# A change to a kernel

A Trainium2 kernel in raw Bass. Each change is traced through the code before it is run; then its result is given, and at the end why.

## The kernel

This version passes the check below. Parts that the changes do not touch are left out, as marked.

~~~python
from contextlib import ExitStack
import numpy as np
import concourse.bass as bass
from concourse import mybir
ALU = mybir.AluOpType
ACT = mybir.ActivationFunctionType
AX = mybir.AxisListType
F32 = mybir.dt.float32
F16 = mybir.dt.float16
I32 = mybir.dt.int32
U32 = mybir.dt.uint32
P = 128
HEADS, DH = 16, 32
LN_EPS, RMS_EPS = 1e-5, 1e-6
X_SCALE = 64.0
W_SCALE = 64.0
QK_SCALE = 16.0
V_SCALE = 64.0
P_LOG_SCALE = float(np.log(4096.0))
F_SCALE = 2.0
# ... lines 21 to 27 left out
    dist = np.where(u > a, -1e30, (u - a) * QK_SCALE * QK_SCALE).astype(np.float32)
    slope = (slopes / (QK_SCALE * QK_SCALE)).astype(np.float32)
    slope = np.append(slope, np.float32(0))
    slope = np.ascontiguousarray(np.broadcast_to(np.concatenate([slope, -slope]), (P, 2 * (HEADS + 1))))
# ... lines 32 to 64 left out
def gated_attention_ffn(nc, x, wqkv, bqkv, wo, bo, gu_packed, gu_scales, dn_packed, dn_scales,
                        dist_t, slope_t, col_t, ident_t, ident16_t, gates, out):
    B, S, D = x.shape
    KT = D // P
    TT = S // P
    F = gu_packed.shape[0] // 2
    FT = F // P
    GROUPS = HEADS * DH // P
    HPG = P // DH
    SUBS = TT // GROUPS
    FW = SUBS * P
    QK_SLOTS = 4
    PRE_SLOTS = QK_SLOTS + TT
# ... lines 78 to 89 left out
    SP = sum(SP_WIDTH)
# ... lines 91 to 115 left out
    with ExitStack() as ctx:
        def sb(name, shape, dt):
            return ctx.enter_context(nc.sbuf_tensor(name, shape, dt))
        def sem(name):
            return ctx.enter_context(nc.semaphore(name))
        wqkv_sb = sb("wqkv_sb", [P, 2, KT, 3 * D], F16)
        wo_sb = sb("wo_sb", [P, 2, KT, D], F16)
        wgu_sb = sb("wgu_sb", [P, 2, KT, 2 * F], F16)
        wdn_sb = sb("wdn_sb", [P, 2, FT, D], F16)
        xT = sb("xT", [P, 2, KT, S], F16)
        vals = sb("vals", [P, TT, HEADS * 2 * DH], F16)
        vals_v = vals[:, :, :].rearrange("p t (h c d) -> p t h c d", h=HEADS, c=2)
        xo = sb("xo", [P, TT, D], F32)
        QN, Q4, K4 = SP, SP + 2 * S, SP + 3 * S
        att = sb("att", [P, SP + 4 * S], F32)
        scores_of = [att[:, SP_AT[k % 4]:SP_AT[k % 4] + (i + 1) * P] for k, i in enumerate(TILE)]
        qk_nat = att[:, QN:Q4].bitcast(F16).rearrange("p (t c s) -> p t c s", t=2, c=2)
        q4 = att[:, Q4:K4].bitcast(F16).rearrange("p (n s) -> p n s", n=2)
        k4 = att[:, K4:K4 + S].bitcast(F16).rearrange("p (n s) -> p n s", n=2)
        x_buf = att[:, 0:TT * D].rearrange("p (t d) -> p t d", t=TT)
        xr = att[:, Q4:Q4 + 4 * D].rearrange("p (n d) -> p n d", n=4)
        hT = sb("hT", [P, 2, FT, FW], F16)
# ... lines 138 to 146 stand in the diff
        slope = sb("slope", [P, 2 * (HEADS + 1)], F32)
        slope_v = slope[:, :].rearrange("p (c h) -> p c h", c=2)
        gslope = sb("gslope", [P, 2, HPG + 1], F32)
        col = sb("col", [P, 16], F32)
        colb = sb("colb", [P, 8], F32)
        stats = sb("stats", [P, TT, 6], F32)
# ... lines 153 to 155 left out
        neghalf = sb("neghalf", [P, TT], F32)
# ... lines 157 to 160 left out
        ssq = sb("ssq", [P, SUBS], F32)
        rbase = sb("rbase", [P, SUBS], F32)
        rr = sb("rr", [P, SUBS], F32)
        longs = ctx.enter_context(nc.psum_tensor("longs", [P, 1024], F32))
        shorts = ctx.enter_context(nc.psum_tensor("shorts", [P, 512], F32))
        pt = [ctx.enter_context(nc.psum_tensor(f"pt{i}", [P, 512], F32)) for i in range(2)]
# ... lines 167 to 176 stand in the diff
        base_done = sem("base_done")
        rstd_done = sem("rstd_done")
        xn_done = sem("xn_done")
        slot_full = sem("slot_full")
# ... lines 181 to 216 left out
        block = ctx.enter_context(nc.Block())
# ... lines 218 to 222 left out
        def _(sp):
            def load_tokens(b):
                sp.dma_start(x_buf[:, :, :], x_t[:, bass.ds(b * TT, TT), :]).then_inc(x_in, 16)
            def stack_head(b, g, j):
                if j == 0:
                    hold(sp, "sp", qk_lo, (b * GROUPS + g) * 4 + (4 + C))
                hold(sp, "sp", slot_full, b * SB + g * STEPS + (PRE_SLOTS + (j - 1) * TT + C))
                rows = slice(DH * j, DH * j + DH)
                for quarter in range(4):
                    place = slice(DH * quarter, DH * quarter + DH)
                    sp.dma_start(q4[place, j % 2, :], qk_nat[rows, 0, quarter // 2, :]).then_inc(q4_in[j % 2], 16)
                    sp.dma_start(k4[place, j % 2, :], qk_nat[rows, 1, quarter % 2, :]).then_inc(q4_in[j % 2], 16)
            def store_gates(b, g, q):
                hold(sp, "sp", g_done, (b * GROUPS + g) * SUBS + (q + 1 + C))
                sp.dma_start(gates[bass.ds((b * TT + g * SUBS + q) * P, P), :], gst[:, :]).then_inc(g_out, 16)
            def row(b, last):
                hold(sp, "sp", out_free, b * TT + C)
                for j in range(HPG):
                    stack_head(b, 0, j)
                with sp.Fori(0, GROUPS - 1) as g:
                    stack_head(b, g + 1, 0)
                    store_gates(b, g, 0)
                    stack_head(b, g + 1, 1)
                    store_gates(b, g, 1)
                    stack_head(b, g + 1, 2)
                    stack_head(b, g + 1, 3)
                store_gates(b, GROUPS - 1, 0)
                hold(sp, "sp", slot_full, b * SB + (PRE_SLOTS + GROUPS * STEPS + C))
                hold(sp, "sp", unit_full, b * UB + (TT + GROUPS * G_UNITS + C))
                if not last:
                    load_tokens(b + 1)
                store_gates(b, GROUPS - 1, 1)
                hold(sp, "sp", g_out, b * (TT * 16) + (TT * 16 + 16))
                for n in range(TT):
                    sp.wait_ge(out_free, b * TT + (n - 3 + C))
# ... lines 258 to 264 stand in the diff
            sp.wait_ge(g_out, B * TT * 16 + 16)
            sp.wait_ge(out_free, B * TT + C)
        @block.gpsimd
        def _(pool):
            for s in (nm_done, o_norm, h_lo, rstd_done, rr_done, res, out_free):
                pool.sem_inc(s, C)
            def token_scales(b):
                pool.wait_ge(base_done, b + (1 + C))
                nc.gpsimd.tensor_tensor(rstd[:, :], base[:, :], neghalf[:, :], ALU.pow).then_inc(rstd_done, 1)
            def exponent_bias(gs, s, neg_slope):
                hold(pool, "pool", slot_free, gs + (s + 1 + C))
                nc.gpsimd.tensor_scalar(nm[:, s % 4:s % 4 + 1], mx[:, s % 4:s % 4 + 1], neg_slope, P_LOG_SCALE,
                                        ALU.mult, ALU.add).then_inc(nm_done, 1)
            def group(b, g, prev, more):
                gs = pool.snap(b * SB + g * STEPS + PRE_SLOTS)
                it = pool.snap(b * GROUPS + g)
                for s in range(STEPS + (0 if more else 3)):
# ... lines 282 to 285 left out
                    if kind == "ffn":
                        pool.wait_ge(h_hi, it * FT + (i + 1 + C))
                        nc.gpsimd.tensor_tensor(hT[:, 1, i, :], th[:, i % 2 * FW:(i % 2 + 1) * FW], hT[:, 0, i, :],
                                                ALU.subtract).then_inc(h_lo, 1)
# ... lines 290 to 294 left out
                    if s > TT and s % TT == 1 or prev and s == 1:
# ... lines 296 to 298 left out
                        nc.gpsimd.tensor_tensor(xo[:, :, bass.ds((g * HPG + j) * DH, DH)], ored[:, :, :],
                                                rsum[:, :].unsqueeze(2).broadcast_to([P, TT, DH]),
                                                ALU.mult).then_inc(o_norm, 1)
# ... lines 302 to 304 left out
            def row(b, last):
                exponent_bias(pool.snap(b * SB + PRE_SLOTS), 0, slope_v[:, 1, 0:1])
                pool.wait_ge(res, b * TT + C)
                group(b, 0, False, True)
                with pool.Fori(1, GROUPS - 1) as g:
                    group(b, g, True, True)
                group(b, GROUPS - 1, True, False)
                for n in range(TT):
                    if n == 4 and not last:
                        token_scales(b + 1)
                    pool.wait_ge(fin, b * 2 * TT + (2 * n + 2 + C))
                    nc.gpsimd.tensor_tensor(xr[:, n % 4, :], gr[:, n % 4, :], xr[:, n % 4, :], ALU.add).then_inc(res, 1)
                    pool.wait_ge(res, b * TT + (n + 1 + C))
                    pool.dma_start(out_rows[bass.ds(b * S + n * P, P), :], xr[:, n % 4, :]).then_inc(out_done[n % 2], 16)
                    if n >= 1:
# ... lines 320 to 325 stand in the diff
        @block.tensor
        def _(pe):
            for s in (slot_full, unit_full, unit_used, work_full):
                pe.sem_inc(s, C)
            def fill_transposes(u0, u, source, blocks):
                pe.wait_ge(unit_lo, u0 + (u - 1 + C))
                for i in range(blocks):
                    mm = nc.tensor.transpose(pt[u % 2][:, i * P:(i + 1) * P], source(i), ident[:, :])
                mm.then_inc(unit_full, 1)
            def products(dst, pairs, part=0, parts=1):
                terms = [(l[a], r[c]) for l, r in pairs for a, c in ((0, 0), (0, 1), (1, 0))]
                n = len(terms)
                for i in range(part * n // parts, (part + 1) * n // parts):
                    mm = nc.tensor.matmul(dst, *terms[i], start=(i == 0), stop=(i == n - 1))
                return mm
# ... lines 341 to 343 left out
            def scores(gs, it, s):
# ... lines 345 to 350 left out
                for c in range(0, width, 512):
                    e = min(c + 512, width)
                    mm = nc.tensor.matmul((shorts, longs)[s % 2][:, c:e], q4[:, j % 2, i * P:(i + 1) * P],
                                          k4[:, j % 2, c:e], start=True, stop=True)
                mm.then_inc(slot_full, 1)
            def group(b, g, prev, more):
# ... lines 357 to 365 left out
                def times_values(s):
# ... lines 367 to 370 left out
                    for n, u in enumerate(units_of(s)):
                        pe.wait_ge(unit_lo, gu + (u + 1 + C))
                        for q in range(min(4, i + 1 - 4 * n)):
                            t = 4 * n + q
                            for c in range(2):
                                mm = nc.tensor.matmul(
# ... lines 377 to 379 left out
                        mm.then_inc(unit_used, 1)
                def piece(n, kind, i, part, parts):
# ... lines 382 to 384 left out
                    if kind == "ffn":
                        c0 = part * F + i * P
                        mm = products(bank[:, part * FW:(part + 1) * FW], [
                            ([wgu_sb[:, c, k, c0:c0 + P] for c in range(2)],
                             [xT[:, c, k, bass.ds(g * FW, FW)] for c in range(2)]) for k in range(KT)])
                    elif kind == "y":
                        if part == 0 and i == 0:
                            pe.wait_ge(h_lo, it * FT + (FT + C))
                        mm = products(bank[:, :], [
                            ([hT[:, c, k, i * P:(i + 1) * P] for c in range(2)],
                             [wdn_sb[:, c, k, :] for c in range(2)]) for k in range(FT)], part, parts)
                    else:
                        mm = products(bank[:, :], qk_pairs(g + 1, i // 2, i % 2), part, parts)
                    if part == parts - 1:
                        mm.then_inc(work_full, 1)
                n = 0
                for s in range(STEPS if more else STEPS + 2):
# ... lines 402 to 407 left out
                        scores(gs, it, s + 2)
                    for kind, i, part, parts in PLAN[more][s]:
                        piece(n, kind, i, part, parts)
# ... lines 411 to 417 stand in the diff
                    pe.wait_ge(xn_done, b * TT + (t + 1 + C))
                    fill_transposes(un, t, lambda i: x_buf[:, t, i * P:(i + 1) * P], KT)
                pe.wait_ge(unit_lo, un + (TT + C))
                for r in range(PRE_SLOTS):
                    pe.wait_ge(slot_free, sl + (max(r - 2, 0) + C))
                    if r < QK_SLOTS:
                        mm = products(three[r % 3], qk_pairs(0, r // 2, r % 2))
                    else:
                        t = r - QK_SLOTS
                        mm = products(three[r % 3], [
# ... lines 428 to 433 stand in the diff
                for s in range(2):
                    scores(sl + PRE_SLOTS, b * GROUPS, s)
                hold(pe, "pe", slot_free, sl + (PRE_SLOTS + C))
                group(b, 0, False, True)
                with pe.Fori(1, GROUPS - 1) as g:
                    group(b, g, True, True)
                group(b, GROUPS - 1, True, False)
                def turn_output(n):
                    if n == 0:
                        pe.wait_ge(o_norm, b * HEADS + (HEADS + C))
                    fill_transposes(un, TT + GROUPS * G_UNITS + n, lambda i: xo[:, n, i * P:(i + 1) * P], KT)
                turn_output(0)
                for n in range(TT):
                    if n + 1 < TT:
                        turn_output(n + 1)
                    pe.wait_ge(slot_free, sl + (PRE_SLOTS + GROUPS * STEPS + max(n - 2, 0) + C))
                    pe.wait_ge(unit_lo, un + (TT + GROUPS * G_UNITS + n + 1 + C))
                    products(three[n % 3], [
                        ([pt_sb[:, n % 4, c, k * P:(k + 1) * P] for c in range(2)],
# ... lines 453 to 459 stand in the diff
        @block.scalar
        def _(act):
            for s in (unit_hi, v_hi, qk_f32, qk_hi, exp_done, th_done, h_hi, ss_done):
                act.sem_inc(s, C)
            def unit_to_hi(u0, u, dst, width, rows):
# ... lines 465 to 468 left out
                nc.scalar.copy(dst, src).then_inc(unit_hi, 1)
            def qk_in_f32(it, g, n, src, full, value):
# ... lines 471 to 473 left out
                nc.scalar.activation(tf[:, :], src, ACT.Identity, bias=colb[:, bass.ds(g + 4 * t, 1)],
                                     scale=col[:, bass.ds(g + 4 * t, 1)]).then_inc(qk_f32, 1)
            def qk_to_hi(it, n):
                act.wait_ge(qk_f32, it * 4 + (n + 1 + C))
                nc.scalar.copy(qk_nat[:, n // 2, 0, n % 2 * 512:(n % 2 + 1) * 512], tf[:, :]).then_inc(qk_hi, 1)
            def group(b, g, prev, more):
# ... lines 480 to 491 left out
                def first_read(n, kind, i):
                    bank = work[BANK[n]]
                    if kind == "ffn":
# ... lines 495 to 499 left out
                        nc.scalar.activation(th[:, i % 2 * FW:(i % 2 + 1) * FW], bank[:, 0:FW], ACT.Tanh,
                                             scale=0.5 / (X_SCALE * F_SCALE)).then_inc(th_done, 1)
                    elif kind == "y":
                        act.wait_ge(work_full, gw + (n + 1 + C))
                        if i == 0:
                            act.wait_ge(h_lo, it * FT + (FT + C))
# ... lines 506 to 514 left out
                def second_read(n, kind, i):
                    if kind == "ffn":
                        act.wait_ge(work_free, gw + (n + 1 + C))
                        nc.scalar.copy(hT[:, 0, i, :], th[:, i % 2 * FW:(i % 2 + 1) * FW]).then_inc(h_hi, 1)
                    elif kind == "y":
                        act.wait_ge(ss_done, it * SUBS + (i + 1 + C))
                        act.wait_ge(rr_done, it * SUBS + (i + 1 + C))
                        nc.scalar.activation(th[:, :], work[BANK[n]][:, :], ACT.Tanh,
                                             scale=rr[:, i % SUBS:i % SUBS + 1]).then_inc(th_done, 1)
                    else:
                        qk_to_hi(it + 1, i)
                for s in range(STEPS if more else STEPS + 3):
# ... lines 527 to 529 left out
                    if (prev or s >= 1) and s <= STEPS:
                        for n, u in enumerate(units_of(s - 1)):
                            w = min(4, TILE[(s - 1) % TT] + 1 - 4 * n) * P
                            act.wait_ge(unit_used, it * G_UNITS + (u - 3 + C))
                            unit_to_hi(gu, u, pt_sb[:, u % 4, 0, 0:w], w, 0)
                    if s < STEPS:
# ... lines 536 to 542 stand in the diff
                    unit_to_hi(un, t, xT[:, 0, :, t * P:(t + 1) * P], KT * P, KT)
                act.wait_ge(fin, b * 2 * TT + C)
                act.wait_ge(res, b * TT + C)
# ... lines 546 to 556 stand in the diff
                with act.Fori(1, GROUPS - 1) as g:
                    group(b, g, True, True)
                group(b, GROUPS - 1, True, False)
                for n in range(TT):
# ... lines 561 to 567 stand in the diff
        @block.vector
        def _(dve):
            for s in (bn_done, mv_done, base_done, xn_done, slot_free, unit_lo, work_free, qk_lo, gslope_done,
                      o_read, rsum_done, ga_done, rb_done, g_done, fin):
                dve.sem_inc(s, C)
            def unit_to_lo(u0, u, dst, hi, width, rows):
# ... lines 574 to 577 left out
                nc.vector.tensor_tensor(dst, src, hi, ALU.subtract).then_inc(unit_lo, 1)
            def qk_to_lo(it, n):
# ... lines 580 to 582 left out
                nc.vector.tensor_tensor(qk_nat[:, t, 1, cols], tf[:, :], qk_nat[:, t, 0, cols],
                                        ALU.subtract).then_inc(qk_lo, 1)
# ... lines 585 to 592 left out
            def group(b, g, prev, more):
# ... lines 594 to 631 left out
                def last_read(n, kind, i):
                    if kind == "y":
# ... lines 634 to 638 left out
                        nc.vector.tensor_scalar(gst[:, :], th[:, :], rr[:, i % SUBS:i % SUBS + 1], None,
                                                ALU.mult).then_inc(g_done, 1)
# ... lines 641 to 659 left out
            def token_stats(b, t):
                nc.vector.bn_stats(stats[:, t, :], x_buf[:, t, :]).then_inc(bn_done, 1)
            def token_base(b):
                bt = dve.snap(b * TT)
                for t in range(TT):
                    hold(dve, "dve", bn_done, bt + (t + 1 + C))
                    nc.vector.bn_aggr(mv[:, t, :], stats[:, t, :]).then_inc(mv_done, 1)
                dve.wait_ge(mv_done, bt + (TT + C))
                nc.vector.tensor_scalar(base[:, :], mv[:, :, 1], X_SCALE ** -2, LN_EPS * X_SCALE ** -2,
                                        ALU.mult, ALU.add).then_inc(base_done, 1)
            def normalise(b, t):
                if t == 0:
# ... lines 672 to 678 stand in the diff
                    unit_to_lo(un, t, xT[:, 1, :, t * P:(t + 1) * P], xT[:, 0, :, t * P:(t + 1) * P], KT * P, KT)
                for n in range(QK_SLOTS):
# ... lines 681 to 686 stand in the diff
                    nc.vector.scalar_tensor_tensor(
# ... lines 688 to 693 stand in the diff
                sl = dve.snap(b * SB)
                bt = dve.snap(b * TT)
                group(b, 0, False, True)
                with dve.Fori(1, GROUPS - 1) as g:
                    group(b, g, True, True)
                group(b, GROUPS - 1, True, False)
                def combine(m):
                    dve.wait_ge(slot_full, sl + (PRE_SLOTS + GROUPS * STEPS + m + 1 + C))
                    dve.wait_ge(fin, bt * 2 + (2 * m + C))
                    nc.vector.scalar_tensor_tensor(out=tf[:, :], in0=three[m % 3],
                                                   scalar=1.0 / (V_SCALE * W_SCALE), in1=bo_sb[:, :],
                                                   op0=ALU.mult, op1=ALU.add).then_inc(fin, 1)
# ... lines 706 to 708 left out
                    nc.vector.tensor_tensor(gr[:, m % 4, :], tf[:, :], gr[:, m % 4, :], ALU.mult).then_inc(fin, 1)
                for n in range(TT):
                    unit_to_lo(un, TT + GROUPS * G_UNITS + n, pt_sb[:, n % 4, 1, :], pt_sb[:, n % 4, 0, :], 512, 0)
                    if not last:
                        if n == 0:
                            dve.wait_ge(x_in, b * 16 + 32)
# ... lines 715 to 717 left out
                        if n == TT // 2:
                            token_base(b + 1)
                    if n >= 1:
                        combine(n - 1)
                    if not last and n > TT // 2:
                        for t in range((n - 5) * TT // 3, (n - 4) * TT // 3):
                            normalise(b + 1, t)
# ... lines 725 to 870 stand in the diff
                nc.vector.tensor_scalar(scl[:, s0:s0 + DN_T * ng].rearrange("p (t g) -> p t g", t=DN_T),
                                        pd[:, :, g0:g0 + ng], unit, None, ALU.mult).then_inc(scl_done, 1)
# ... lines 873 to 930 stand in the diff
    import concourse.bacc as bacc
    from concourse.bass_utils import run_bass_kernel_spmd
    nc = bacc.Bacc("TRN2", target_bir_lowering=False, num_devices=1)
    arrays = {name: np.ascontiguousarray(inputs[name]) for name in _INS}
    arrays |= {f"const_{k}": v for k, v in shape_constants(arrays["L0_attn_x"].shape[1]).items()}
    args = [nc.dram_tensor(f"in_{k}", a.shape, mybir.dt.from_np(a.dtype), kind="ExternalInput").ap()
# ... lines 937 to 942 left out
~~~

## The check

Each version is built for the chip and then run in the instruction-level simulator with its race detector on. The run must end, and the outputs must be finite and agree with the reference within bounds. A version can fail by a data race, a semaphore race, a deadlock, NaN or inf, wrong values, a read of memory that it has not written, or a refusal by the build. The simulator fills memory that was never written with NaN and refuses most reads of bytes that still belong to an earlier tile.

## Change 1, to the kernel above

~~~diff
--- before.py
+++ after.py
@@ -138,9 +138,10 @@
         gr = hT[:, :, :, :].rearrange("p c k t -> p (c k t)")[:, 0:8 * D].bitcast(F32).rearrange("p (n d) -> p n d", n=4)
         pt_sb = sb("pt_sb", [P, 4, 2, 512], F16)
         dist = sb("dist", [P, S], F32)
-        tf = sb("tf", [P, 512], F32)
-        th = sb("th", [P, 512], F32)
-        gst = sb("gst", [P, D], F32)
+        tmp = sb("tmp", [P, 3 * 512], F32)
+        tf = tmp[:, 0:512]
+        th = tmp[:, 512:1024]
+        gst = tmp[:, 1024:1536]
         bo_sb = sb("bo_sb", [P, D], F32)
         ored = sb("ored", [P, TT, DH], F32)
         ident = sb("ident", [P, P], F32)
@@ -167,10 +168,67 @@
         three = [shorts[:, :], longs[:, 0:512], longs[:, 512:1024]]
         ops = ctx.enter_context(nc.psum_tensor("ops", [P, TT * 2 * DH], F32))
         work = [ctx.enter_context(nc.psum_tensor(f"work{i}", [P, 512], F32)) for i in range(2)]
-        prepare_weights(nc, wqkv, bqkv, wo, bo, gu_packed, gu_scales, dn_packed, dn_scales,
-                        dist_t, slope_t, col_t, ident_t, ident16_t, wqkv_sb, wo_sb, wgu_sb, wdn_sb,
-                        xo, vals, xT, att, hT, pt_sb, dist, slope, col, colb, ident, bo_sb, neghalf,
-                        [*three, work[1][:, :]], pt, work[0])
+        GU_T = 2 * FT
+        DN_T = D // P
+        WORDS = D // 8
+        DN_WORDS = F // 8
+        xo_f = xo[:, :, :].rearrange("p t d -> p (t d)")
+        wo_in = xo_f[:, 0:KT * D].rearrange("p (k d) -> p k d", k=KT)
+        gu_in = xo_f[:, KT * D:KT * D + GU_T * WORDS].bitcast(U32).rearrange("p (t w) -> p t w", t=GU_T)
+        signs = xo_f[:, 0:1024].bitcast(U32).rearrange("p (k w) -> p k w", k=4)
+        mags = [a.bitcast(U32).rearrange("p (k w) -> p k w", k=4) for a in (xo_f[:, 1024:2048], dist[:, :])]
+        dn_in = tmp[:, 512:512 + DN_T * DN_WORDS].bitcast(U32).rearrange("p (t w) -> p t w", t=DN_T)
+        vals_f = vals[:, :, :].rearrange("p t n -> p (t n)").bitcast(F32)
+        xT_f = xT[:, :, :, :].rearrange("p c k t -> p (c k t)").bitcast(F32)
+        wqkv_in = [a[:, n * 3 * D:(n + 1) * 3 * D] for a in (vals_f, xT_f) for n in range(2)]
+        hT_f = hT[:, :, :, :].rearrange("p c k t -> p (c k t)").bitcast(F32)
+        wf = [pt_sb[:, :, :, :].rearrange("p a b c -> p (a b c)").bitcast(F32), hT_f[:, 0:2048]]
+        gus_in = hT_f[:, 0:GU_T * P // 2].bitcast(F16)[0:KT, :]
+        dns_in = hT_f[:, 1408:1408 + D // 2].bitcast(F16)[0:FT, :]
+        assert GU_T * P // 2 <= 1408 and 1408 + D // 2 <= 2048
+        batches = []
+        for t0 in range(0, GU_T, 4):
+            n = min(4, GU_T - t0)
+            batches.append((gu_in[:, t0:t0 + n, :], t0 * KT, n, KT,
+                            [[wgu_sb[:, c, g, t0 * P:(t0 + n) * P] for c in range(2)] for g in range(KT)]))
+        scale0 = GU_T * KT
+        for g0 in range(0, FT, 4):
+            ng = min(4, FT - g0)
+            batches.append((dn_in[:, :, g0 * 16:(g0 + ng) * 16], scale0, DN_T, ng,
+                            [[wdn_sb[:, c, g0 + g, :] for c in range(2)] for g in range(ng)]))
+            scale0 += DN_T * ng
+        scl = hT_f[:, 2048:2048 + scale0]
+        ident16 = hT_f[:, 2200:2208].bitcast(F16)[0:16, :]
+        bv_in = hT_f[:, 2210:2210 + KT]
+        bv_rows = hT_f[:, 2220:2220 + KT * P].bitcast(F16).rearrange("p (c k m) -> p c k m", c=2, k=KT)
+        banks = [work[0][:, :], work[1][:, :], ops[:, :]]
+        first_of = [sum(x[3] for x in batches[:k]) for k in range(len(batches) + 1)]
+        def decoding_beside(r, decode, finish):
+            if r + 3 < len(batches):
+                decode(r + 3)
+            if 1 <= r and r + 1 < len(batches):
+                finish(r + 1)
+        w_in = [sem(f"w_in{k}") for k in range(KT)]
+        wo_loaded = sem("wo_loaded")
+        gu_loaded = sem("gu_loaded")
+        dn_loaded = sem("dn_loaded")
+        scales_in = sem("scales_in")
+        ident_in = sem("ident_in")
+        small_in = sem("small_in")
+        dist_in = sem("dist_in")
+        split_hi = sem("split_hi")
+        split_lo = sem("split_lo")
+        scales_t = sem("scales_t")
+        bias_done = sem("bias_done")
+        bv_done = sem("bv_done")
+        bv_wo = sem("bv_wo")
+        scl_done = sem("scl_done")
+        bits = sem("bits")
+        codes = sem("codes")
+        wf_done = sem("wf_done")
+        bank_full = sem("bank_full")
+        bank_hi = sem("bank_hi")
+        bank_lo = sem("bank_lo")
         x_in = sem("x_in")
         bn_done = sem("bn_done")
         mv_done = sem("mv_done")
@@ -258,7 +316,15 @@
                     sp.dma_start(xr[:, n % 4, :], x_rows[bass.ds(b * S + n * P, P), :]).then_inc(xr_in[n % 4], 16)
                     sp.dma_start(gr[:, n % 4, :], gates[bass.ds(b * S + n * P, P), :]).then_inc(xr_in[n % 4], 16)
             sp.sem_inc(g_out, 16)
+            sp.dma_start(gu_in, gu_packed.bitcast(U32).rearrange("(t p) w -> p t w", p=P)).then_inc(gu_loaded, 16)
             load_tokens(0)
+            for k in range(KT):
+                sp.dma_start(wqkv_in[k], wqkv[k * P:(k + 1) * P, :]).then_inc(w_in[k], 16)
+            sp.dma_start(wo_in, wo.rearrange("(k p) d -> p k d", p=P)).then_inc(wo_loaded, 16)
+            sp.dma_start(dn_in, dn_packed.bitcast(U32).rearrange("(t p) w -> p t w", p=P)).then_inc(dn_loaded, 16)
+            sp.wait_ge(wf_done, 4 * (len(batches) - (len(batches) + 1) % 2 - 1) + 4 * (len(batches) % 2 == 0))
+            sp.dma_start(dist[:, :], dist_t).then_inc(dist_in, 16)
+            sp.wait_ge(dist_in, 16)
             with sp.Fori(0, B - 1) as b:
                 row(b, False)
             row(B - 1, True)
@@ -320,6 +386,17 @@
                         stored(b, n - 1)
                 stored(b, TT - 1)
             token_scales(0)
+            for k, (_, s0, no, ng, _) in enumerate(batches):
+                pool.wait_ge(codes, k + 1)
+                if k >= 2:
+                    pool.wait_ge(bank_full, first_of[k - 1])
+                blocks = no * ng
+                for q in range(4):
+                    nc.gpsimd.tensor_tensor(
+                        wf[k % 2][:, 0:blocks * P].rearrange("p (b w e) -> p b w e", b=blocks, e=8)[:, :, :, q::4],
+                        mags[k % 2][:, q, 0:blocks * 16].bitcast(F16).rearrange("p (b w e) -> p b w e", b=blocks, e=2),
+                        scl[:, s0:s0 + blocks].unsqueeze(2).unsqueeze(3).broadcast_to([P, blocks, 16, 2]),
+                        ALU.mult).then_inc(wf_done, 1)
             with pool.Fori(0, B - 1) as b:
                 row(b, False)
             row(B - 1, True)
@@ -411,7 +488,7 @@
                         n += part == parts - 1
                     if late:
                         times_values(s - 2)
-            def prepare(b):
+            def prepare(b, beside=None):
                 sl = pe.snap(b * SB)
                 un = pe.snap(b * UB)
                 for t in range(TT):
@@ -428,6 +505,8 @@
                             ([xT[:, c, k, t * P:(t + 1) * P] for c in range(2)],
                              [wqkv_sb[:, c, k, 2 * D:3 * D] for c in range(2)]) for k in range(KT)])
                     mm.then_inc(slot_full, 1)
+                    if beside:
+                        beside(r)
             def row(b, last):
                 sl = pe.snap(b * SB)
                 un = pe.snap(b * UB)
@@ -453,7 +532,34 @@
                          [wo_sb[:, c, k, :] for c in range(2)]) for k in range(KT)]).then_inc(slot_full, 1)
                 if not last:
                     prepare(b + 1)
-            prepare(0)
+            def transpose_batch(k):
+                _, _, no, ng, _ = batches[k]
+                pe.wait_ge(wf_done, 4 * (k + 1))
+                for g in range(ng):
+                    n = first_of[k] + g
+                    if n >= 3:
+                        pe.wait_ge(bank_lo, n - 2)
+                    for i in range(no):
+                        a = (i * ng + g) * P
+                        mm = nc.tensor.transpose(banks[n % 3][:, i * P:(i + 1) * P], wf[k % 2][:, a:a + P], ident[:, :])
+                    mm.then_inc(bank_full, 1)
+            pe.wait_ge(scales_in, 16 * 3)
+            pg = work[0][:, :].bitcast(F16)
+            for t in range(GU_T):
+                nc.tensor.transpose(pg[:, t * KT:(t + 1) * KT], gus_in[:, t * P:(t + 1) * P], ident16[0:KT, 0:KT])
+            pd = work[1][:, :].bitcast(F16)
+            for t in range(DN_T):
+                mm = nc.tensor.transpose(pd[:, t * 16:t * 16 + FT], dns_in[:, t * P:(t + 1) * P], ident16[0:FT, 0:FT])
+            mm.then_inc(scales_t, 1)
+            pe.wait_ge(ident_in, 16)
+            transpose_batch(0)
+            pe.wait_ge(split_lo, 1 + KT)
+            prepare(0, lambda r: decoding_beside(r, lambda k: None, transpose_batch))
+            pe.wait_ge(bv_done, 2)
+            pe.wait_ge(bank_lo, first_of[-1])
+            products(ops[:, :], [([bv_rows[:, a, k, :] for a in range(2)], [wo_sb[:, c, k, :] for c in range(2)])
+                                 for k in range(KT)]).then_inc(bv_wo, 1)
+            pe.wait_ge(bias_done, 2)
             with pe.Fori(0, B - 1) as b:
                 row(b, False)
             row(B - 1, True)
@@ -536,7 +642,7 @@
                         exponent(s)
                     if fill:
                         second_read(*fill)
-            def prepare(b):
+            def prepare(b, beside=None):
                 un = act.snap(b * UB)
                 sl = act.snap(b * SB)
                 for t in range(TT):
@@ -546,11 +652,15 @@
                 for n in range(QK_SLOTS):
                     qk_in_f32(b * GROUPS, 0, n, three[n % 3], slot_full, sl + (n + 1 + C))
                     qk_to_hi(b * GROUPS, n)
+                    if beside:
+                        beside(n)
                 for t in range(TT):
                     r = QK_SLOTS + t
                     act.wait_ge(slot_full, sl + (r + 1 + C))
                     nc.scalar.activation(vals_v[:, t, :, 0, :], three[r % 3].rearrange("p (h d) -> p h d", h=HEADS),
                                          ACT.Copy, scale=V_SCALE / (X_SCALE * W_SCALE)).then_inc(v_hi, 1)
+                    if beside:
+                        beside(r)
             def row(b, last):
                 un = act.snap(b * UB)
                 group(b, 0, False, True)
@@ -561,7 +671,32 @@
                     unit_to_hi(un, TT + GROUPS * G_UNITS + n, pt_sb[:, n % 4, 0, :], 512, 0)
                 if not last:
                     prepare(b + 1)
-            prepare(0)
+            act.dma_start(gus_in, gu_scales).then_inc(scales_in, 16)
+            act.dma_start(dns_in, dn_scales).then_inc(scales_in, 16)
+            act.dma_start(ident16, ident16_t[0:16, 0:16]).then_inc(scales_in, 16)
+            act.dma_start(ident[:, :], ident_t).then_inc(ident_in, 16)
+            act.dma_start(slope[:, :], slope_t).then_inc(small_in, 16)
+            act.dma_start(col[:, :], col_t).then_inc(small_in, 16)
+            with nc.allow_non_contiguous_dma(reason="1024 biases, once"):
+                act.dma_start(colb[:, :], bqkv[0:2 * D].rearrange("(t p) -> p t", p=P)).then_inc(small_in, 16)
+                act.dma_start(bv_in, bqkv[2 * D:3 * D].rearrange("(t p) -> p t", p=P)).then_inc(small_in, 16)
+            act.dma_start(bo_sb[:, :], bo.partition_broadcast(P)).then_inc(small_in, 16)
+            def split(source, hi, loaded):
+                act.wait_ge(loaded, 16)
+                nc.scalar.activation(hi, source, ACT.Copy, scale=W_SCALE).then_inc(split_hi, 1)
+            def batch_to_hi(k):
+                _, _, no, ng, dst = batches[k]
+                for g in range(ng):
+                    n = first_of[k] + g
+                    act.wait_ge(bank_full, n + 1)
+                    nc.scalar.copy(dst[g][0], banks[n % 3][:, 0:no * P]).then_inc(bank_hi, 1)
+            for k in range(KT):
+                split(wqkv_in[k], wqkv_sb[:, 0, k, :], w_in[k])
+            split(wo_in, wo_sb[:, 0, :, :], wo_loaded)
+            batch_to_hi(0)
+            act.wait_ge(split_lo, 1 + KT)
+            act.wait_ge(bias_done, 1)
+            prepare(0, lambda r: decoding_beside(r, lambda k: None, batch_to_hi))
             with act.Fori(0, B - 1) as b:
                 row(b, False)
             row(B - 1, True)
@@ -672,7 +807,7 @@
                     dve.wait_ge(rstd_done, b + (1 + C))
                 nc.vector.tensor_scalar(x_buf[:, t, :], x_buf[:, t, :], mv[:, t, 0:1], rstd[:, t:t + 1],
                                         ALU.subtract, ALU.mult).then_inc(xn_done, 1)
-            def prepare(b):
+            def prepare(b, beside=None):
                 un = dve.snap(b * UB)
                 sl = dve.snap(b * SB)
                 for t in range(TT):
@@ -681,6 +816,8 @@
                     dve.wait_ge(qk_f32, b * GROUPS * 4 + (n + 1 + C))
                     dve.sem_inc(slot_free, 1)
                     qk_to_lo(b * GROUPS, n)
+                    if beside:
+                        beside(n)
                 for t in range(TT):
                     r = QK_SLOTS + t
                     dve.wait_ge(v_hi, b * TT + (t + 1 + C))
@@ -688,6 +825,10 @@
                         out=vals_v[:, t, :, 1, :], in0=three[r % 3].rearrange("p (h d) -> p h d", h=HEADS),
                         scalar=V_SCALE / (X_SCALE * W_SCALE), in1=vals_v[:, t, :, 0, :],
                         op0=ALU.mult, op1=ALU.subtract).then_inc(slot_free, 1)
+                    if beside:
+                        beside(r)
+                if beside:
+                    dve.wait_ge(dist_in, 16)
                 masked_max(sl + PRE_SLOTS, un + TT, 0)
             def row(b, last):
                 un = dve.snap(b * UB)
@@ -725,146 +866,39 @@
                 combine(TT - 1)
                 if not last:
                     prepare(b + 1)
-            dve.wait_ge(x_in, 16)
-            for t in range(TT):
-                token_stats(0, t)
-            token_base(0)
-            for t in range(TT):
-                normalise(0, t)
-            prepare(0)
-            with dve.Fori(0, B - 1) as b:
-                row(b, False)
-            row(B - 1, True)
-def prepare_weights(nc, wqkv, bqkv, wo, bo, gu_packed, gu_scales, dn_packed, dn_scales,
-                    dist_t, slope_t, col_t, ident_t, ident16_t, wqkv_sb, wo_sb, wgu_sb, wdn_sb,
-                    xo, vals, xT, att, hT, pt_sb, dist, slope, col, colb, ident, bo_sb, neghalf,
-                    banks, pt, work):
-    D = wo.shape[0]
-    KT = D // P
-    GU_T = gu_packed.shape[0] // P
-    FT = GU_T // 2
-    WORDS = D // 8
-    DN_T = D // P
-    DN_WORDS = dn_packed.shape[1]
-    xo_f = xo[:, :, :].rearrange("p t d -> p (t d)")
-    wo_in = xo_f[:, 0:KT * D].rearrange("p (k d) -> p k d", k=KT)
-    gu_in = xo_f[:, KT * D:KT * D + GU_T * WORDS].bitcast(U32).rearrange("p (t w) -> p t w", t=GU_T)
-    vals_f = vals[:, :, :].rearrange("p t n -> p (t n)").bitcast(F32)
-    xT_f = xT[:, :, :, :].rearrange("p c k t -> p (c k t)").bitcast(F32)
-    wqkv_in = [a[:, n * 3 * D:(n + 1) * 3 * D] for a in (vals_f, xT_f) for n in range(2)]
-    att_f = att[:, :]
-    dn_in = att_f[:, 0:DN_T * DN_WORDS].bitcast(U32).rearrange("p (t w) -> p t w", t=DN_T)
-    o = DN_T * DN_WORDS
-    mags = att_f[:, o:o + 1024].bitcast(U32).rearrange("p (k w) -> p k w", k=4)
-    signs = att_f[:, o + 1024:o + 2048].bitcast(U32).rearrange("p (k w) -> p k w", k=4)
-    wf = att_f[:, o + 2048:o + 4096]
-    gus_in = pt_sb[:, :, :, :].rearrange("p a b c -> p (a b c)")[0:KT, 0:GU_T * P]
-    batches = []
-    for t0 in range(0, GU_T, 4):
-        n = min(4, GU_T - t0)
-        batches.append((gu_in[:, t0:t0 + n, :], t0 * KT, n, KT,
-                        [[wgu_sb[:, c, g, t0 * P:(t0 + n) * P] for c in range(2)] for g in range(KT)]))
-    scale0 = GU_T * KT
-    for g0 in range(0, FT, 4):
-        ng = min(4, FT - g0)
-        batches.append((dn_in[:, :, g0 * 16:(g0 + ng) * 16], scale0, DN_T, ng,
-                        [[wdn_sb[:, c, g0 + g, :] for c in range(2)] for g in range(ng)]))
-        scale0 += DN_T * ng
-    with ExitStack() as ctx:
-        def sem(name):
-            return ctx.enter_context(nc.semaphore(name))
-        hT_f = hT[:, :, :, :].rearrange("p c k t -> p (c k t)")
-        scl = hT_f[:, 0:2 * scale0].bitcast(F32)
-        dns = hT_f[:, 2 * scale0:2 * scale0 + D]
-        dns_in = dns[0:FT, :]
-        bv_in = att_f[:, o + 4096:o + 4096 + KT]
-        bv_rows = att_f[:, o + 4112:o + 4112 + KT * P].bitcast(F16).rearrange("p (c k m) -> p c k m", c=2, k=KT)
-        ident16 = hT_f[0:16, 2 * scale0 + D:2 * scale0 + D + 16]
-        w_in = [sem(f"w_in{k}") for k in range(KT)]
-        wo_loaded = sem("wo_loaded")
-        gu_loaded = sem("gu_loaded")
-        small_in = sem("small_in")
-        split_hi = sem("split_hi")
-        split_lo = sem("split_lo")
-        scales_t = sem("scales_t")
-        bias_done = sem("bias_done")
-        bv_done = sem("bv_done")
-        bv_wo = sem("bv_wo")
-        scl_done = sem("scl_done")
-        bits = sem("bits")
-        codes = sem("codes")
-        wf_done = sem("wf_done")
-        bank_full = sem("bank_full")
-        bank_hi = sem("bank_hi")
-        bank_lo = sem("bank_lo")
-        block = ctx.enter_context(nc.Block())
-        @block.sync
-        def _(sp):
-            sp.dma_start(gu_in, gu_packed.bitcast(U32).rearrange("(t p) w -> p t w", p=P)).then_inc(gu_loaded, 16)
-            sp.dma_start(dn_in, dn_packed.bitcast(U32).rearrange("(t p) w -> p t w", p=P)).then_inc(gu_loaded, 16)
-            sp.dma_start(gus_in, gu_scales).then_inc(gu_loaded, 16)
-            sp.dma_start(dns_in, dn_scales).then_inc(gu_loaded, 16)
-            sp.dma_start(ident16[:, :], ident16_t[0:16, 0:16]).then_inc(gu_loaded, 16)
-            sp.dma_start(ident[:, :], ident_t).then_inc(gu_loaded, 16)
-            for k in range(KT):
-                sp.dma_start(wqkv_in[k], wqkv[k * P:(k + 1) * P, :]).then_inc(w_in[k], 16)
-            sp.dma_start(wo_in, wo.rearrange("(k p) d -> p k d", p=P)).then_inc(wo_loaded, 16)
-            sp.dma_start(dist[:, :], dist_t).then_inc(small_in, 16)
-            sp.dma_start(slope[:, :], slope_t).then_inc(small_in, 16)
-            sp.dma_start(col[:, :], col_t).then_inc(small_in, 16)
-            with nc.allow_non_contiguous_dma(reason="1024 biases, once"):
-                sp.dma_start(colb[:, :], bqkv[0:2 * D].rearrange("(t p) -> p t", p=P)).then_inc(small_in, 16)
-                sp.dma_start(bv_in, bqkv[2 * D:3 * D].rearrange("(t p) -> p t", p=P)).then_inc(small_in, 16)
-            sp.dma_start(bo_sb[:, :], bo.partition_broadcast(P)).then_inc(small_in, 16)
-            sp.wait_ge(small_in, 16 * 6)
-        @block.tensor
-        def _(pe):
-            pe.wait_ge(gu_loaded, 16 * 6)
-            pg = pt[0][:, :].bitcast(F16)
-            for t in range(GU_T):
-                nc.tensor.transpose(pg[:, t * KT:(t + 1) * KT], gus_in[:, t * P:(t + 1) * P], ident16[0:KT, 0:KT])
-            pd = pt[1][:, :].bitcast(F16)
-            for t in range(DN_T):
-                mm = nc.tensor.transpose(pd[:, t * 16:t * 16 + FT], dns_in[:, t * P:(t + 1) * P], ident16[0:FT, 0:FT])
-            mm.then_inc(scales_t, 1)
-            pe.wait_ge(bv_done, 2)
-            terms = [(bv_rows[:, a, k, :], wo_sb[:, c, k, :]) for k in range(KT) for a, c in ((0, 0), (0, 1), (1, 0))]
-            for i, (l, r) in enumerate(terms):
-                mm = nc.tensor.matmul(work[:, :], l, r, start=(i == 0), stop=(i == len(terms) - 1))
-            mm.then_inc(bv_wo, 1)
-            n = 0
-            for k, (_, _, no, ng, _) in enumerate(batches):
-                pe.wait_ge(wf_done, 4 * (k + 1))
+            def decode(k):
+                words, _, no, ng, _ = batches[k]
+                nw = no * ng * 16
+                m = mags[k % 2]
+                if k >= 1:
+                    dve.wait_ge(codes, k)
+                if k >= 2:
+                    dve.wait_ge(wf_done, 4 * (k - 1))
+                for q in range(4):
+                    for dst, bit, mask in ((m, 9 - 4 * q, 0x0E000E00), (signs, 12 - 4 * q, 0x80008000)):
+                        op = ALU.logical_shift_left if bit >= 0 else ALU.logical_shift_right
+                        nc.vector.tensor_scalar(dst[:, q, 0:nw].rearrange("p (t w) -> p t w", t=no), words,
+                                                abs(bit), mask, op, ALU.bitwise_and).then_inc(bits, 1)
+                dve.wait_ge(bits, 8 * (k + 1))
+                nc.vector.tensor_tensor(m[:, :, 0:nw], m[:, :, 0:nw], signs[:, :, 0:nw],
+                                        ALU.bitwise_or).then_inc(codes, 1)
+            def batch_to_lo(k):
+                _, _, no, ng, dst = batches[k]
                 for g in range(ng):
-                    if n >= 4:
-                        pe.wait_ge(bank_lo, n - 3)
-                    for i in range(no):
-                        a = (i * ng + g) * P
-                        mm = nc.tensor.transpose(banks[n % 4][:, i * P:(i + 1) * P], wf[:, a:a + P], ident[:, :])
-                    mm.then_inc(bank_full, 1)
-                    n += 1
-        @block.scalar
-        def _(act):
-            def split(source, hi, loaded):
-                act.wait_ge(loaded, 16)
-                nc.scalar.activation(hi, source, ACT.Copy, scale=W_SCALE).then_inc(split_hi, 1)
-            split(wo_in, wo_sb[:, 0, :, :], wo_loaded)
-            for k in range(KT):
-                split(wqkv_in[k], wqkv_sb[:, 0, k, :], w_in[k])
-            n = 0
-            for _, _, no, ng, dst in batches:
-                for g in range(ng):
-                    act.wait_ge(bank_full, n + 1)
-                    nc.scalar.copy(dst[g][0], banks[n % 4][:, 0:no * P]).then_inc(bank_hi, 1)
-                    n += 1
-        @block.vector
-        def _(dve):
+                    n = first_of[k] + g
+                    dve.wait_ge(bank_hi, n + 1)
+                    nc.vector.tensor_tensor(dst[g][1], banks[n % 3][:, 0:no * P], dst[g][0],
+                                            ALU.subtract).then_inc(bank_lo, 1)
+            def split(n, source, hi, lo):
+                dve.wait_ge(split_hi, n + 1)
+                nc.vector.scalar_tensor_tensor(out=lo, in0=source, scalar=W_SCALE, in1=hi, op0=ALU.mult,
+                                               op1=ALU.subtract).then_inc(split_lo, 1)
             nc.vector.memset(neghalf[:, :], -0.5)
             unit = F_SCALE * 2.0 ** 14
             dve.wait_ge(scales_t, 1)
-            nc.vector.tensor_scalar(scl[:, 0:GU_T * KT], pt[0][:, :].bitcast(F16)[:, 0:GU_T * KT], unit, None,
+            nc.vector.tensor_scalar(scl[:, 0:GU_T * KT], work[0][:, :].bitcast(F16)[:, 0:GU_T * KT], unit, None,
                                     ALU.mult).then_inc(scl_done, 1)
-            pd = pt[1][:, :].bitcast(F16)[:, 0:DN_T * 16].rearrange("p (t g) -> p t g", t=DN_T)
+            pd = work[1][:, :].bitcast(F16)[:, 0:DN_T * 16].rearrange("p (t g) -> p t g", t=DN_T)
             s0, parts = GU_T * KT, 1
             for g0 in range(0, FT, 4):
                 ng = min(4, FT - g0)
@@ -873,58 +907,36 @@
                 s0 += DN_T * ng
                 parts += 1
             dve.wait_ge(scl_done, parts)
-            def decode(k):
-                words, s0, no, ng, _ = batches[k]
-                nw = no * ng * 16
-                if k >= 1:
-                    dve.wait_ge(wf_done, 4 * k)
-                for q in range(4):
-                    for dst, bit, mask in ((mags, 9 - 4 * q, 0x0E000E00), (signs, 12 - 4 * q, 0x80008000)):
-                        op = ALU.logical_shift_left if bit >= 0 else ALU.logical_shift_right
-                        nc.vector.tensor_scalar(dst[:, q, 0:nw].rearrange("p (t w) -> p t w", t=no), words,
-                                                abs(bit), mask, op, ALU.bitwise_and).then_inc(bits, 1)
-                dve.wait_ge(bits, 8 * (k + 1))
-                nc.vector.tensor_tensor(mags[:, :, 0:nw], mags[:, :, 0:nw], signs[:, :, 0:nw],
-                                        ALU.bitwise_or).then_inc(codes, 1)
-                dve.wait_ge(codes, k + 1)
-                blocks = no * ng
-                if k >= 1:
-                    dve.wait_ge(bank_full, sum(x[3] for x in batches[:k]))
-                for q in range(4):
-                    nc.vector.tensor_tensor(
-                        wf[:, 0:blocks * P].rearrange("p (b w e) -> p b w e", b=blocks, e=8)[:, :, :, q::4],
-                        mags[:, q, 0:nw].bitcast(F16).rearrange("p (b w e) -> p b w e", b=blocks, e=2),
-                        scl[:, s0:s0 + blocks].unsqueeze(2).unsqueeze(3).broadcast_to([P, blocks, 16, 2]),
-                        ALU.mult).then_inc(wf_done, 1)
-            def lows(k):
-                n = sum(x[3] for x in batches[:k])
-                _, _, no, ng, dst = batches[k]
-                for g in range(ng):
-                    dve.wait_ge(bank_hi, n + 1)
-                    nc.vector.tensor_tensor(dst[g][1], banks[n % 4][:, 0:no * P], dst[g][0],
-                                            ALU.subtract).then_inc(bank_lo, 1)
-                    n += 1
-            def split(k, source, hi, lo):
-                dve.wait_ge(split_hi, k + 1)
-                nc.vector.scalar_tensor_tensor(out=lo, in0=source, scalar=W_SCALE, in1=hi, op0=ALU.mult,
-                                               op1=ALU.subtract).then_inc(split_lo, 1)
-            split(0, wo_in, wo_sb[:, 0, :, :], wo_sb[:, 1, :, :])
-            dve.wait_ge(small_in, 16 * 6)
+            dve.wait_ge(x_in, 16)
+            for t in range(TT):
+                token_stats(0, t)
+            token_base(0)
+            for t in range(TT):
+                normalise(0, t)
+            for k in range(KT):
+                split(k, wqkv_in[k], wqkv_sb[:, 0, k, :], wqkv_sb[:, 1, k, :])
+            split(KT, wo_in, wo_sb[:, 0, :, :], wo_sb[:, 1, :, :])
+            dve.wait_ge(small_in, 16 * 5)
+            nc.vector.tensor_tensor(colb[:, :], colb[:, :], col[:, 8:16], ALU.mult).then_inc(bias_done, 1)
             rows = bv_in.unsqueeze(2).broadcast_to([P, KT, P])
             nc.vector.tensor_scalar(bv_rows[:, 0, :, :], rows, V_SCALE, None, ALU.mult).then_inc(bv_done, 1)
             dve.wait_ge(bv_done, 1)
             nc.vector.scalar_tensor_tensor(out=bv_rows[:, 1, :, :], in0=rows, scalar=V_SCALE, in1=bv_rows[:, 0, :, :],
                                            op0=ALU.mult, op1=ALU.subtract).then_inc(bv_done, 1)
-            for k in range(len(batches)):
-                decode(k)
-                if k < KT:
-                    split(k + 1, wqkv_in[k], wqkv_sb[:, 0, k, :], wqkv_sb[:, 1, k, :])
-                lows(k)
-            nc.vector.tensor_tensor(colb[:, :], colb[:, :], col[:, 8:16], ALU.mult).then_inc(bias_done, 1)
+            dve.wait_ge(gu_loaded, 16)
+            dve.wait_ge(dn_loaded, 16)
+            dve.wait_ge(split_lo, 1 + KT)
+            decode(0)
+            decode(1)
+            batch_to_lo(0)
+            decode(2)
+            prepare(0, lambda r: decoding_beside(r, decode, batch_to_lo))
             dve.wait_ge(bv_wo, 1)
-            nc.vector.scalar_tensor_tensor(out=bo_sb[:, :], in0=work[:, :], scalar=1.0 / (V_SCALE * W_SCALE),
+            nc.vector.scalar_tensor_tensor(out=bo_sb[:, :], in0=ops[:, :], scalar=1.0 / (V_SCALE * W_SCALE),
                                            in1=bo_sb[:, :], op0=ALU.mult, op1=ALU.add).then_inc(bias_done, 1)
-            dve.wait_ge(bias_done, 2)
+            with dve.Fori(0, B - 1) as b:
+                row(b, False)
+            row(B - 1, True)
 _INS = ["L0_attn_x", "L0_attn_Wqkv", "L0_attn_bqkv", "L0_attn_Wo", "L0_attn_bo", "L0_ffn_gate_up_packed",
         "L0_ffn_gate_up_scales", "L0_ffn_down_packed", "L0_ffn_down_scales"]
 def kernel(**inputs):
~~~

### Trace

1. The diff, hunk by hunk.
 - `tf`, `th`, `gst` become slices of one `tmp` [P, 1536].
 - The `prepare_weights` call goes. Its views now sit in `xo`, `vals`, `xT`, `dist`, `tmp`, `hT`, `pt_sb`, with `banks` = work0, work1, ops. It adds semaphores, `first_of` and `decoding_beside`.
 - sync: weight loads, then a wait on `wf_done` and the `dist` load.
 - gpsimd: a new loop that builds `wf` for every batch.
 - tensor: `beside` in `prepare`, `transpose_batch`, scale transposes, bias product.
 - scalar: small loads, `split`, `batch_to_hi`, `beside`.
 - vector: `decode`, `batch_to_lo`, `split`, `beside`, `dist_in` wait; the old block with its own semaphores is removed.

2. Shapes. D = HEADS*DH = 512, so KT = 4 and DN_T = 4. `mags` views `dist` as four rows that must hold up to 256 words each, which fits S = 1024, TT = 8, PRE_SLOTS = 12. F is not printed. The assert `GU_T * P // 2 <= 1408` allows GU_T up to 22, FT up to 11; `gr` needs FT of at least 8. With FT = 11: six gate/up batches of ng = 4, then three down batches of 4, 4, 3. That is nine batches, and `first_of` = 0, 4, 8, 12, 16, 20, 24, 28, 32, 35. With FT = 8 it would be six batches; the first entries are the same.

3. Does the `tmp` overlay collide? `dn_in` covers 512 to 512 + 4*176 = 1216, which is `th` and part of `gst`. During `prepare`, ScalarE writes only `tf`, 0 to 512. `th` is written in `group`, behind `work_full` from a PE that has passed `bank_lo`. The overlay is safe as to placement.

4. Do the `hT` views overlap? `wf[1]` is 0 to 2048, `scl` 2048 to 2180, `ident16` 2200 to 2208, `bv_in` 2210 to 2214, `bv_rows` 2220 to 2732, in 2816 words. `gus_in` (0 to 1408) and `dns_in` (1408 to 1664) are overwritten by batch 1's `wf`. Pool reaches that after `codes` 2, which VectorE posts after `scales_t` and `scl_done`. Closed by `dve.wait_ge(scales_t, 1)`.

5. Do `signs` and `mags[0]` overwrite `wo_in`? They do share bytes 0 to 2048 words of `xo`, but `dve.wait_ge(split_lo, 1 + KT)` precedes `decode(0)`, and the splits are the last readers. `xT` and `vals` hold `wqkv_in`; ScalarE waits on the same count before `prepare`. Closed.

6. Is `dist` loaded too early? For nine batches the wait is 4*(9 - 0 - 1) + 0 = 32, all eight batches 0 to 7; the last odd batch is 7. Pool is the sole incrementer. VectorE waits on `dist_in` before `masked_max`. Counts of `small_in` (five DMAs, 80) and `scales_in` (three, 48) agree with their waits.

7. PSUM at the start: `pg` and `pd` lie in work0 and work1. `transpose_batch(0)` starts with `pe.wait_ge(wf_done, 4)`, and Pool's products depend on `codes`, after VectorE's reads of both banks. The Trainium skill says transposes of 2-byte elements write pairs; an odd FT = 11 zeroes slot 11 of a 16-slot stride, which is unread. Closed.

8. Does every batch get each stage? The helper reads `if r + 3 < len(batches): decode(r + 3)` and `if 1 <= r and r + 1 < len(batches): finish(r + 1)`.
 - VectorE decodes: 0, 1, 2 explicitly, then r = 0 gives 3, r = 1 gives 4, up to r = 5 giving 8. All nine.
 - PE transposes: `transpose_batch(0)` explicitly; r = 0 gives none, because 1 <= 0 is false; r = 1 gives batch 2, r = 2 gives batch 3, r = 7 gives batch 8. Batch 1 is not transposed.
 - ScalarE: `batch_to_hi(0)`, then the same sequence 2 to 8.
 - VectorE lows: `batch_to_lo(0)`, then 2 to 8.
 Could another printed line call batch 1? The only calls besides the helper are those with argument 0; `prepare(b + 1)` passes no `beside`. So batch 1 is skipped on all three engines.

9. Does the skip stall or only leave weights unwritten? The numbers are absolute: `n = first_of[k] + g`. After batch 0, `bank_full` = 4, `bank_hi` = 4, and `bank_lo` = 4.
 - PE at r = 1 runs `transpose_batch(2)`: `wf_done` must reach 12. Pool at k = 2 waits `bank_full` >= `first_of[1]` = 4, met, and `codes` 3, met by `decode(2)`. So 12 is reached.
 - Then g = 0, n = 8: `pe.wait_ge(bank_lo, n - 2)` asks for 6. `bank_lo` is 4.
 - The only increments of `bank_lo` are in `batch_to_lo`. VectorE's next is batch 2, after `dve.wait_ge(bank_hi, 9)`. `bank_hi` is 4 and comes only from ScalarE's `batch_to_hi(2)`, after `act.wait_ge(bank_full, 9)`. `bank_full` is 4 and comes from the PE that is waiting.
 The three engines form a cycle. Pool at k = 3 also waits on `bank_full` >= 8, which does not come.

10. Can execution get that far? PE reaches r = 0 and r = 1 once `xn_done`, `unit_lo` and the splits are met. ScalarE's `prepare` needs `fin` and `res`, which start at C, and `bias_done` 1, posted before VectorE's `prepare`. Nothing printed blocks the earlier part. If something unseen did block it, the run would still stop. The cycle does not depend on timing: the totals fall short by four on every schedule.

11. Weighing: the overlays of steps 3 to 7 are ordered by waits, and no data race was found before the stall. The missing batch 1 means wrong weights in principle, but the wait on `bank_lo` 6 is met first and cannot be satisfied. The forecast is a deadlock in the preparation of the first row, certain on every schedule.

Verdict before the run: it deadlocks (chance of passing: 3 in 100).

### Result

The version deadlocked.

~~~text
DeadlockException: Deadlock detected!
simulate(): machine quiescent with 52 timeline(s) still parked — deadlock:
  core 0 I-11347: parked on SemWait { wait: SyncWait { sync_type: semaphore, id: 121, ant_name: Some("bank_full"), wait_mode: sem_ge_imm, wait_value: Some(9), wait_reg: None }, receive_overhead_ns: 8 }
  core 0 I-14997: parked on SemWait { wait: SyncWait { sync_type: semaphore, id: 122, ant_name: Some("bank_hi"), wait_mode: sem_ge_imm, wait_value: Some(9), wait_reg: None }, receive_overhead_ns: 7 }
  core 0 I-2272: parked on SemWait { wait: SyncWait { sync_type: semaphore, id: 123, ant_name: Some("bank_lo"), wait_mode: sem_ge_imm, wait_value: Some(6), wait_reg: None }, receive_overhead_ns: 29 }
[cut]
~~~

## Trying a fix

Steps 8 and 9 found it: `1 <= r` drops batch 1, so the parked waits are PE's `bank_lo` 6, ScalarE's `bank_full` 9 and VectorE's `bank_hi` 9; the message's rest is cut. The shared helper must finish batch 1 at r = 0, keeping all three engines aligned.

~~~diff
--- before.py
+++ after.py
@@ -207,5 +207,5 @@
             if r + 3 < len(batches):
                 decode(r + 3)
-            if 1 <= r and r + 1 < len(batches):
+            if r + 1 < len(batches):
                 finish(r + 1)
         w_in = [sem(f"w_in{k}") for k in range(KT)]
~~~

At r = 0, `decode(3)` needs `wf_done` 8, which needs no transpose of batch 1. PE then fills banks 4 to 7, needing at most `bank_lo` 5, and ScalarE and VectorE drain them. Batch 2 finds its counts met, and Pool's batch 3 gets `bank_full` 8. For nine likely batches the `dist` wait of 32 covers batch 7. The remaining risk is an overlay race or a wrong value later in the run that the deadlock hid. Chance of passing: 88 in 100.

The patched version deadlocked.

~~~text
DeadlockException: Deadlock detected!
simulate(): machine quiescent with 5 timeline(s) still parked — deadlock:
  Core 0: DVE waits for PE, PE waits for DVE.
  The program has branches, so an instruction said to be still to come may never run.
  Core 0: DVE is stuck at I-15162 (EventSemaphore, just before kernel.py:725): slot_full (Sem130) is 28 and must be >= 29. PE I-2587 (Matmult, kernel.py:430) would add 1, but comes 4 instructions after I-2571, where PE is stuck; 219 more instructions would add to it.
  Core 0: PE is stuck at I-2571 (RegisterMove, just after kernel.py:416): bias_done (Sem114) is 1 and must be >= 2. DVE I-15165 (TensorScalarPtr, kernel.py:935) would add 1, but comes 3 instructions after I-15162, where DVE is stuck.
[cut]
~~~

### A second try, on top of the first

The first fault is gone and another that it hid now shows: the preparation runs through. `slot_full` is 28, so all 12 `PRE_SLOTS` are counted, likely on a base of 16, and 29 is the first score tile. VectorE waits for it likely in `masked_max(sl + PRE_SLOTS, un + TT, 0)`, the end of `prepare(0)`. PE issues that tile in `row`, after `pe.wait_ge(bias_done, 2)`. `bias_done` is 1; the second increment is VectorE's `bo_sb` product, placed by the change after `prepare(0, ...)`. The rest of the message is cut. A repair has to post `bias_done` 2 before VectorE needs a score. Moving the `bv_wo` wait and the product before `masked_max` does so, and keeps PE's wait, which guards `ops` against later writes.

~~~diff
--- before.py
+++ after.py
@@ -829,4 +829,7 @@
                         beside(r)
                 if beside:
+                    dve.wait_ge(bv_wo, 1)
+                    nc.vector.scalar_tensor_tensor(out=bo_sb[:, :], in0=ops[:, :], scalar=1.0 / (V_SCALE * W_SCALE),
+                                                   in1=bo_sb[:, :], op0=ALU.mult, op1=ALU.add).then_inc(bias_done, 1)
                     dve.wait_ge(dist_in, 16)
                 masked_max(sl + PRE_SLOTS, un + TT, 0)
@@ -932,7 +935,4 @@
             decode(2)
             prepare(0, lambda r: decoding_beside(r, decode, batch_to_lo))
-            dve.wait_ge(bv_wo, 1)
-            nc.vector.scalar_tensor_tensor(out=bo_sb[:, :], in0=ops[:, :], scalar=1.0 / (V_SCALE * W_SCALE),
-                                           in1=bo_sb[:, :], op0=ALU.mult, op1=ALU.add).then_inc(bias_done, 1)
             with dve.Fori(0, B - 1) as b:
                 row(b, False)
~~~

At the new place VectorE has posted every `bank_lo` and all `slot_free` counts of `prepare`, so PE can finish its preparation and post `bv_wo` without a score. VectorE then posts `bias_done` 2, PE issues the scores, and `masked_max` proceeds. The block runs once, as only the first call passes `beside`. The `dist` load needs only Pool's `wf_done`. What remains is a race or wrong values in the rows. Chance of passing: 84 in 100.

The patched version passed the check.

The pass confirms both edits together; the second was not run alone, and the patched version was not run on a chip. It cures both deadlocks and gives up no overlap that could have run. The first forecast's "PE then fills banks 4 to 7" is false: these are fills n = 4 to 7 in three banks. That VectorE waits inside `masked_max` was inferred: the lines of that function are left out. The second try's "A repair has to post `bias_done` 2 before VectorE needs a score" is too strict: TensorE's wait could instead move behind the first scores, which write `shorts` and `longs` and not `ops` (not run). The `dist` wait needs mending for an even batch count: six give 20, but batch 5 ends at 24.

## Why change 1 failed

The first rule comes from the code: the targets are absolute, `n = first_of[k] + g`, so a skipped batch leaves the bank waits of TensorE, ScalarE and VectorE short in every later batch, and no order of events makes up for it. Before the change, `prepare_weights` walked every batch in plain loops.

The second rule is that a phase must not wait for work whose release the waiting engine gives only after the phase. TensorE issues `scores` in `row`, behind `pe.wait_ge(bias_done, 2)`. VectorE ended `prepare(0, ...)` with `masked_max`, which needs the first of those scores, and raised `bias_done` to 2 only afterwards. Before the change `prepare_weights` was a block of its own: VectorE finished the bias product in it before `prepare(0)` began, and TensorE had no such wait in front of `row`.

The Trainium skill counts an unsatisfiable set of semaphore waits among the usual causes of kernel hangs, so a chip would hang too (not run).

The trace in hindsight. The forecast was right. Step 9 decided it, on step 8's finding that batch 1 is skipped. Nine batches hold: `bv_rows` ends at word 2732, which needs FT of 11 at 256 words each, and the assert caps FT at 11. The result settles step 10's doubt about getting that far. The trace stopped at the first cycle and passed over the second, which the first try's run showed: `masked_max` ahead of the second `bias_done` increment. Step 6 checked the `dist` wait for nine batches only. Step 3's account of `group` rests partly on left-out lines. The patched version passed, so no race behind the two cycles was found.

To carry over. When a loop over batches is unrolled into callbacks with guards, list which batch each engine handles, explicit calls included, and compare any gap with waits that use absolute counts. Check also that no wait inside a phase depends, directly or through another engine, on work that the waiting engine does only after the phase.
